# A change to a kernel

A Trainium2 kernel in raw Bass. Each change is traced through the code before it is run; then its result is given, and at the end why.

## The inputs

From the reference program:

~~~python
kernel_name = 'mk_dlrm_tower_d1_rec_r8_db43e5'
~~~

The reference program's inputs, by name, type and shape:

~~~text
r_dense_x: float32 [512, 128]
ids: int32 [512, 26]
tbl_0: float32 [1000, 128]
tbl_1: float32 [1250, 128]
tbl_2: float32 [1250, 128]
tbl_3: float32 [12500, 128]
tbl_4: float32 [1000, 128]
tbl_5: float32 [1250, 128]
tbl_6: float32 [12500, 128]
tbl_7: float32 [1000, 128]
tbl_8: float32 [125000, 128]
tbl_9: float32 [1250, 128]
tbl_10: float32 [1250, 128]
tbl_11: float32 [1000, 128]
tbl_12: float32 [1000, 128]
tbl_13: float32 [1000, 128]
tbl_14: float32 [1250, 128]
tbl_15: float32 [1000, 128]
tbl_16: float32 [12500, 128]
tbl_17: float32 [1000, 128]
tbl_18: float32 [12500, 128]
tbl_19: float32 [12500, 128]
tbl_20: float32 [1250, 128]
tbl_21: float32 [1250, 128]
tbl_22: float32 [12500, 128]
tbl_23: float32 [1000, 128]
tbl_24: float32 [1250, 128]
tbl_25: float32 [12500, 128]
W_top1: float32 [479, 512]
b_top1: float32 [512]
W_top2: float32 [512, 256]
b_top2: float32 [256]
W_top3: float32 [256, 1]
~~~

## The kernel

This version passes the check below.

~~~python
from contextlib import ExitStack
import numpy as np
import concourse.bass as bass
from concourse import mybir
P = 128
B = 512
D = 128
N_FIELDS = 26
N_SLOTS = 27
N1, N2 = 512, 256
TILES = B // P
Q = 4
G = P // Q
PAD = 32
ONEHOT = [0, 4, 7, 11, 12, 13, 15, 17, 23]
OH_CHUNKS = 8
OH_K = P
OH_ROWS = OH_K * OH_CHUNKS
GATHERED = [f for f in range(N_FIELDS) if f not in ONEHOT]
NG = len(GATHERED)
NO = len(ONEHOT)
SLOT_FIELD = [N_FIELDS] + GATHERED + ONEHOT
FULL_BANKS = (NG - 1) // 4
BANK_SLOTS = [range(4 * n + 1, 4 * n + 5) for n in range(FULL_BANKS)]
BANK_SLOTS += [slots for slots in (range(4 * FULL_BANKS + 1, NG), range(NG, NG + 1)) if slots]
NT = len(BANK_SLOTS)
TR_OUT = [(NT + 1) // 2, NT // 2]
DVE_CHUNKS = ((0, 1), (2, 3, 4))
SHARED = 5
SHARED_COLS = 192
ACT_COLS = (OH_CHUNKS - SHARED) * B - SHARED_COLS
WARM_UP = (4, 6)
WEIGHTS_AFTER = 3
TABLES = 2
WEIGHTS = 6 * 16
NJ = N_SLOTS - 1
SET_G = 4
SETS = G // SET_G
GRAM_BANKS = 3
RECTS = [(1, 2)] + [(j, 3) for j in range(3, N_SLOTS, 3)]
NC = 3
def rect_at(r):
    return sum(nj * (j0 + nj - 1) for j0, nj in RECTS[:r])
N_PACKED = rect_at(len(RECTS))
assert N_PACKED <= NC * P
ACT_RECTS_EARLY = [8, 7, 6]
ACT_RECTS_LATE = [5, 4]
EARLY_J = RECTS[6][0] - 1
ALU = mybir.AluOpType
ACT = mybir.ActivationFunctionType
F32 = mybir.dt.float32
F16 = mybir.dt.float16
F32R = mybir.dt.float32r
BF16 = mybir.dt.bfloat16
I32 = mybir.dt.int32
def tower(nc, dense, ids, ids_by_field, tables, w1_pairs, w1_dense, b1, w2, b2, w3, out):
    with ExitStack() as ctx:
        def sb(name, shape, dt=F32):
            return ctx.enter_context(nc.sbuf_tensor(name, shape, dt))
        def psum(name, shape):
            return ctx.enter_context(nc.psum_tensor(name, shape, F32))
        def sem(name):
            return ctx.enter_context(nc.semaphore(name))
        ids_sb = sb("ids_sb", [P, TILES, N_FIELDS], I32)
        dense_sb = sb("dense_sb", [P, TILES, D])
        rows = sb("rows", [P, TILES, NG, D])
        xt = sb("xt", [P, TILES, P, PAD])
        dense_t = sb("dense_t", [P, TILES, P])
        gram_sb = sb("gram_sb", [P, NJ, G])
        pairs = sb("pairs", [P, NJ, PAD])
        packed = sb("packed", [P, NC * P])
        pairs_t = sb("pairs_t", [P, NC, P])
        h1 = sb("h1", [P, N1 // P, P])
        h2 = sb("h2", [P, N2 // P, P])
        y_sb = sb("y_sb", [P, TILES])
        w1p_sb = sb("w1p_sb", [P, NC, N1])
        w1d_sb = sb("w1d_sb", [P, N1])
        w2_sb = sb("w2_sb", [P, N1 // P, N2])
        w3_sb = sb("w3_sb", [P, N2 // P])
        b1_sb = sb("b1_sb", [P, N1 // P])
        b2_sb = sb("b2_sb", [P, N2 // P])
        ident = sb("ident", [P, P])
        zeros = sb("zeros", [P, B], BF16)
        row_of = sb("row_of", [P, OH_CHUNKS], I32)
        field_of = sb("field_of", [NO, NO], I32)
        row_f = sb("row_f", [P, OH_CHUNKS])
        row_neg = sb("row_neg", [P, OH_CHUNKS])
        field_ids = sb("field_ids", [NO, B], I32)
        field_ids16 = sb("field_ids16", [NO, B], F16)
        select = sb("select", [NO, NO, OH_K], F16)
        distance = sb("distance", [P, ACT_COLS])
        onehot = sb("onehot", [P, 2, OH_CHUNKS, B], F32R)
        table = sb("table", [P, TABLES, OH_CHUNKS, D])
        high = sb("high", [P, 2, OH_CHUNKS, D], F32R)
        low = sb("low", [P, 2, OH_CHUNKS, D], F32R)
        tr_ps = [psum(f"tr_ps{i}", [P, 4, P]) for i in range(2)]
        gram_ps = [psum(f"gram_ps{i}", [P, 512]) for i in range(GRAM_BANKS)]
        act_ps = psum("act_ps", [P, 512])
        dve_ps = psum("dve_ps", [P, 512])
        top_ps = psum("top_ps", [P, 4, P])
        pick_ps = gram_ps[1:]
        ids_ps_dve = [dve_ps, gram_ps[0]]
        ids_ps_act = [act_ps[:], top_ps[:].rearrange("p c n -> p (c n)")]
        h1_ps = [act_ps[:, 0:P], act_ps[:, P:2 * P], dve_ps[:, 0:P], dve_ps[:, P:2 * P]]
        h1_ps_last = [act_ps[:, 0:P], tr_ps[1][:, 0, :], dve_ps[:, 0:P], tr_ps[0][:, 0, :]]
        h2_ps = [top_ps[:, 0, :], top_ps[:, 1, :]]
        h2_ps_last = [act_ps[:, 0:P], dve_ps[:, 0:P]]
        y_ps = top_ps[:, 2, 0:1]
        ids_in = sem("ids_in")
        dense_in = sem("dense_in")
        weights_in = sem("weights_in")
        field_ids_in = sem("field_ids_in")
        table_in = [sem(f"table_in{i}") for i in range(TABLES)]
        gathered = [[sem(f"gathered{t}_{n}") for n in range(NT)] for t in range(TILES)]
        zeros_ready = sem("zeros_ready")
        ident_zero = sem("ident_zero")
        ident_ready = sem("ident_ready")
        row_ready = sem("row_ready")
        pad_zero = sem("pad_zero")
        row_f_ready = sem("row_f_ready")
        row_neg_ready = sem("row_neg_ready")
        select_ready = sem("select_ready")
        ids16_ready = sem("ids16_ready")
        ids_spread = sem("ids_spread")
        distance_ready = sem("distance_ready")
        high_ready = sem("high_ready")
        onehot_dve = sem("onehot_dve")
        onehot_act = sem("onehot_act")
        low_ready = sem("low_ready")
        pick_done = sem("pick_done")
        pick_out = sem("pick_out")
        dense_ready = sem("dense_ready")
        dense_out = sem("dense_out")
        tr_ready = sem("tr_ready")
        tr_out_dve = sem("tr_out_dve")
        tr_out_act = sem("tr_out_act")
        gram_ready = sem("gram_ready")
        gram_out_dve = sem("gram_out_dve")
        gram_out_act = sem("gram_out_act")
        pairs_ready = sem("pairs_ready")
        packed_dve = sem("packed_dve")
        packed_act = sem("packed_act")
        back_ready = sem("back_ready")
        back_out_dve = sem("back_out_dve")
        back_out_act = sem("back_out_act")
        h1_ready = sem("h1_ready")
        h1_out_dve = sem("h1_out_dve")
        h1_out_act = sem("h1_out_act")
        h2_ready = sem("h2_ready")
        h2_out_dve = sem("h2_out_dve")
        h2_out_act = sem("h2_out_act")
        y_ready = sem("y_ready")
        y_out = sem("y_out")
        stored = sem("stored")
        block = ctx.enter_context(nc.Block())
        def gram_block(s, q):
            return gram_sb[PAD * q:PAD * q + NJ, :, s * SET_G:(s + 1) * SET_G]
        def gram_block_ps(s, q):
            v = gram_ps[s % GRAM_BANKS][PAD * q:PAD * q + NJ, 0:SET_G * Q * NJ].rearrange("i (g n) -> i g n", g=SET_G)
            return v[:, :, q * NJ:(q + 1) * NJ].rearrange("i g j -> i j g")
        def group_order(bank, w):
            return bank[:, 0:w, :].rearrange("d s (q g) -> d g q s", q=Q)
        def tile_slots(t, n):
            slots = BANK_SLOTS[n]
            return xt[:, t, :, slots[0]:slots[-1] + 1].rearrange("d (g q) s -> d g q s", q=Q)
        def rect(r):
            j0, nj = RECTS[r]
            ni = j0 + nj - 1
            to = packed[:, rect_at(r):rect_at(r) + nj * ni].rearrange("p (j i) -> p j i", j=nj)
            return to, pairs[:, j0 - 1:j0 - 1 + nj, 0:ni]
        @block.sync
        def _(sp):
            sp.dma_start(ids_sb[:], ids.rearrange("(p t) f -> p t f", t=TILES)).then_inc(ids_in, 16)
            for o, f in enumerate(ONEHOT):
                if o >= TABLES:
                    sp.wait_ge(low_ready, o - TABLES + 1)
                sp.dma_start(table[0:OH_K, o % TABLES], tables[f].rearrange("(p c) d -> p c d", c=OH_CHUNKS)
                             ).then_inc(table_in[o % TABLES], 16)
                if o == TABLES - 1:
                    sp.dma_start(dense_sb[:], dense.rearrange("(p t) d -> p t d", t=TILES)).then_inc(dense_in, 16)
                if o == WEIGHTS_AFTER:
                    sp.dma_start(w1p_sb[:], w1_pairs).then_inc(weights_in, 16)
                    sp.dma_start(w1d_sb[:], w1_dense).then_inc(weights_in, 16)
                    sp.dma_start(w2_sb[:], w2.rearrange("(c k) n -> k c n", k=P)).then_inc(weights_in, 16)
                    sp.dma_start(w3_sb[:], w3).then_inc(weights_in, 16)
                    sp.dma_start(b1_sb[:], b1).then_inc(weights_in, 16)
                    sp.dma_start(b2_sb[:], b2).then_inc(weights_in, 16)
            sp.wait_ge(y_out, TILES)
            sp.dma_start(out.rearrange("(p t) o -> p (t o)", t=TILES), y_sb[:]).then_inc(stored, 16)
            sp.wait_ge(stored, 16)
        @block.gpsimd
        def _(pool):
            pool.memset(ident[:], 0.0).then_inc(ident_zero, 1)
            pool.iota(field_of[:], pattern=[[OH_CHUNKS, NO]], base=0, channel_multiplier=0).then_inc(row_ready, 1)
            pool.iota(row_of[:], pattern=[[1, OH_CHUNKS]], base=0, channel_multiplier=OH_CHUNKS).then_inc(row_ready, 1)
            pool.wait_ge(ident_zero, 1)
            pool.affine_select(out=ident[:], in_=ident[:], compare_op=ALU.not_equal, fill=1.0, base=0,
                               pattern=[[-1, P]], channel_multiplier=1).then_inc(ident_ready, 1)
            pool.wait_ge(ids_in, 16)
            for t in range(TILES):
                for n in range(NT):
                    for s in BANK_SLOTS[n]:
                        f = SLOT_FIELD[s]
                        pool.indirect_dma_start(rows[:, t, s - 1, :], None, tables[f],
                                                bass.IndirectOffsetOnAxis(ids_sb[:, t, f:f + 1], 0)
                                                ).then_inc(gathered[t][n], 16)
        @block.scalar
        def _(act):
            act.dma_start(field_ids[:], ids_by_field).then_inc(field_ids_in, 16)
            def picked(o):
                act.wait_ge(pick_done, o + 1)
                act.activation(xt[:, :, :, NG + 1 + o], pick_ps[o % 2][:].rearrange("d (t p) -> d t p", t=TILES),
                               ACT.Copy).then_inc(pick_out, 1)
            def transposed(t, banks):
                for n in banks:
                    if n % 2 == 1:
                        act.wait_ge(tr_ready, t * NT + (n + 1))
                        act.activation(tile_slots(t, n), group_order(tr_ps[1], len(BANK_SLOTS[n])), ACT.Copy
                                       ).then_inc(tr_out_act, 1)
            def gram(t, sets=range(SETS)):
                for s in sets:
                    act.wait_ge(gram_ready, t * SETS + (s + 1))
                    for q in (0, 1):
                        last = act.activation(gram_block(s, q), gram_block_ps(s, q), ACT.Copy)
                    last.then_inc(gram_out_act, 1)
            def back(n):
                act.wait_ge(back_ready, n)
                act.activation(pairs_t[:, 0:NC - 1, :].rearrange("k c p -> k (c p)"), gram_ps[0][:, 0:(NC - 1) * P],
                               ACT.Copy).then_inc(back_out_act, 1)
            def first_layer(n):
                act.wait_ge(h1_ready, n * (N1 // P))
                for m in (0, 1):
                    act.activation(h1[:, m, :], h1_ps[m], ACT.Relu, bias=b1_sb[:, m:m + 1]).then_inc(h1_out_act, 1)
            def second_layer(n):
                act.wait_ge(h2_ready, n)
                for m in (0, 1):
                    last = act.activation(h2[:, m, :], h2_ps[m], ACT.Relu, bias=b2_sb[:, m:m + 1])
                last.then_inc(h2_out_act, 1)
            def third_layer(n):
                act.wait_ge(y_ready, n)
                act.activation(y_sb[:, bass.ds(n - 1, 1)], y_ps, ACT.Copy).then_inc(y_out, 1)
            def pack(n):
                act.wait_ge(pairs_ready, 2 * n)
                for r in ACT_RECTS_EARLY:
                    act.activation(*rect(r), ACT.Copy)
                act.wait_ge(pairs_ready, 2 * n + 1)
                for r in ACT_RECTS_LATE:
                    last = act.activation(*rect(r), ACT.Copy)
                last.then_inc(packed_act, 1)
            def step(t, third):
                if third:
                    transposed(t, (0, 1))
                pack(t)
                if third:
                    second_layer(t - 1)
                back(t)
                transposed(t, (2, 3))
                if third:
                    third_layer(t - 1)
                transposed(t, range(4, NT))
                first_layer(t)
                gram(t)
            def act_part(c):
                return (0, SHARED_COLS) if c == SHARED else ((c - SHARED) * B - SHARED_COLS, 0)
            def onehots(o):
                act.wait_ge(ids_spread, o + 1)
                if o:
                    act.wait_ge(onehot_act, o)
                for c in range(SHARED, OH_CHUNKS):
                    at, cols = act_part(c)
                    last = act.activation(distance[0:OH_K, at:at + B - cols], ids_ps_act[o % 2][0:OH_K, cols:], ACT.Abs,
                                          bias=row_neg[0:OH_K, c:c + 1])
                last.then_inc(distance_ready, 1)
                if o >= 2:
                    act.wait_ge(pick_done, o - 1)
                act.wait_ge(table_in[o % TABLES], 16 * (o // TABLES + 1))
                act.activation(high[0:OH_K, o % 2], table[0:OH_K, o % TABLES], ACT.Copy).then_inc(high_ready, 1)
                act.wait_ge(distance_ready, o + 1)
                act.activation(onehot[0:OH_K, o % 2].rearrange("k c b -> k (c b)")[:, OH_CHUNKS * B - ACT_COLS:],
                               distance[0:OH_K], ACT.Relu, scale=-1.0, bias=1.0).then_inc(onehot_act, 1)
            act.wait_ge(row_f_ready, 1)
            act.activation(row_neg[:], row_f[:], ACT.Copy, scale=-1.0).then_inc(row_neg_ready, 1)
            act.wait_ge(row_neg_ready, 1)
            for o in range(NO):
                if o == NO - 1:
                    transposed(0, (0, 1))
                onehots(o)
                if o >= 1:
                    picked(o - 1)
                if o == 2:
                    act.wait_ge(dense_ready, 1)
                    act.activation(xt[:, :, :, 0].rearrange("d t (g q) -> d t g q", q=Q),
                                   tr_ps[0][:, :, :].rearrange("d t (q g) -> d t g q", q=Q), ACT.Copy)
                    act.activation(dense_t[:], tr_ps[0][:, :, :], ACT.Copy).then_inc(dense_out, 1)
            transposed(0, range(2, NT))
            picked(NO - 1)
            transposed(1, (0, 1))
            act.wait_ge(pairs_ready, 1)
            gram(0)
            act.wait_ge(weights_in, WEIGHTS)
            step(1, False)
            with act.Fori(2, TILES) as t:
                step(t, True)
            pack(TILES)
            second_layer(TILES - 1)
            back(TILES)
            third_layer(TILES - 1)
            for k, m in enumerate((0, 1)):
                act.wait_ge(h1_ready, (TILES - 1) * (N1 // P) + 2 * k + 1)
                act.activation(h1[:, m, :], h1_ps_last[m], ACT.Relu, bias=b1_sb[:, m:m + 1]).then_inc(h1_out_act, 1)
            act.wait_ge(h2_ready, TILES)
            act.activation(h2[:, 0, :], h2_ps_last[0], ACT.Relu, bias=b2_sb[:, 0:1]).then_inc(h2_out_act, 1)
            third_layer(TILES)
        @block.vector
        def _(dve):
            dve.memset(zeros[:], 0.0).then_inc(zeros_ready, 1)
            dve.wait_ge(row_ready, 2)
            dve.tensor_copy(row_f[:], row_of[:]).then_inc(row_f_ready, 1)
            dve.wait_ge(row_f_ready, 1)
            dve.tensor_scalar(select[:], field_of[:].rearrange("k (o p) -> k o p", p=1
                                                               ).to_broadcast([NO, NO, OH_K]),
                              row_f[0:NO, 0:1], None, ALU.is_equal).then_inc(select_ready, 1)
            dve.wait_ge(field_ids_in, 16)
            dve.tensor_copy(field_ids16[:], field_ids[:]).then_inc(ids16_ready, 1)
            def transposed(t, banks):
                for n in banks:
                    if n % 2 == 0:
                        dve.wait_ge(tr_ready, t * NT + (n + 1))
                        dve.tensor_copy(tile_slots(t, n), group_order(tr_ps[0], len(BANK_SLOTS[n]))
                                        ).then_inc(tr_out_dve, 1)
            for o in range(NO):
                b = o % 2
                if o == NO - 1:
                    transposed(0, (0, 1))
                dve.wait_ge(ids_spread, o + 1)
                if o >= 2:
                    dve.wait_ge(pick_done, o - 1)
                for cs in DVE_CHUNKS:
                    shape = [OH_K, len(cs), B]
                    dve.tensor_tensor(onehot[0:OH_K, b, cs[0]:cs[-1] + 1],
                                      ids_ps_dve[b][0:OH_K].rearrange("k (c b) -> k c b", c=1).to_broadcast(shape),
                                      row_f[0:OH_K, cs[0]:cs[-1] + 1].rearrange("k (c b) -> k c b", b=1
                                                                                ).to_broadcast(shape),
                                      ALU.is_equal).then_inc(onehot_dve, 1)
                dve.tensor_scalar(onehot[0:OH_K, b, SHARED, 0:SHARED_COLS], ids_ps_dve[b][0:OH_K, 0:SHARED_COLS],
                                  row_f[0:OH_K, SHARED:SHARED + 1], None, ALU.is_equal).then_inc(onehot_dve, 1)
                if o < TILES:
                    dve.memset(xt[:, o, :, N_SLOTS:PAD], 0.0).then_inc(pad_zero, 1)
                dve.wait_ge(high_ready, o + 1)
                dve.tensor_tensor(low[0:OH_K, b], table[0:OH_K, o % TABLES], high[0:OH_K, b].bitcast(F32),
                                  ALU.subtract).then_inc(low_ready, 1)
            def gram(t, sets=range(SETS)):
                for s in sets:
                    dve.wait_ge(gram_ready, t * SETS + (s + 1))
                    for q in (2, 3):
                        last = dve.tensor_copy(gram_block(s, q), gram_block_ps(s, q))
                    last.then_inc(gram_out_dve, 1)
            def squares(n):
                dve.wait_ge(gram_out_act, n * SETS)
                dve.wait_ge(gram_out_dve, n * SETS)
                for j in (slice(EARLY_J, NJ), slice(0, EARLY_J)):
                    dve.transpose(pairs[:, j].rearrange("p j i -> p (j i)"), gram_sb[:, j].rearrange("p j g -> p (j g)")
                                  ).then_inc(pairs_ready, 1)
            def pack(n):
                dve.wait_ge(pairs_ready, 2 * n + 1)
                for r in range(len(RECTS)):
                    if r not in ACT_RECTS_EARLY + ACT_RECTS_LATE:
                        last = dve.tensor_copy(*rect(r))
                last.then_inc(packed_dve, 1)
            def back(n):
                dve.wait_ge(back_ready, n)
                dve.tensor_copy(pairs_t[:, NC - 1, :], gram_ps[1][:, 0:P]).then_inc(back_out_dve, 1)
            def first_layer(n):
                dve.wait_ge(h1_ready, n * (N1 // P))
                for m in (2, 3):
                    dve.tensor_scalar(h1[:, m, :], h1_ps[m], b1_sb[:, m:m + 1], 0.0, ALU.add, ALU.max
                                      ).then_inc(h1_out_dve, 1)
            transposed(0, range(2, NT))
            dve.memset(packed[:, N_PACKED:], 0.0)
            dve.memset(gram_sb[:], 0.0).then_inc(pairs_ready, 1)
            transposed(1, (0, 1))
            dve.wait_ge(pairs_ready, 1)
            gram(0)
            dve.wait_ge(weights_in, WEIGHTS)
            squares(1)
            pack(1)
            back(1)
            transposed(1, range(2, NT))
            first_layer(1)
            gram(1)
            with dve.Fori(2, TILES) as t:
                squares(t)
                pack(t)
                transposed(t, (0, 1))
                back(t)
                transposed(t, range(2, NT))
                first_layer(t)
                gram(t)
            squares(TILES)
            pack(TILES)
            back(TILES)
            for k, m in enumerate((2, 3)):
                dve.wait_ge(h1_ready, (TILES - 1) * (N1 // P) + 2 * k + 2)
                dve.tensor_scalar(h1[:, m, :], h1_ps_last[m], b1_sb[:, m:m + 1], 0.0, ALU.add, ALU.max
                                  ).then_inc(h1_out_dve, 1)
            dve.wait_ge(h2_ready, TILES + 1)
            dve.tensor_scalar(h2[:, 1, :], h2_ps_last[1], b2_sb[:, 1:2], 0.0, ALU.add, ALU.max
                              ).then_inc(h2_out_dve, 1)
        @block.tensor
        def _(pe):
            def spread(o):
                for ps in (ids_ps_dve[o % 2], ids_ps_act[o % 2]):
                    last = pe.matmul(ps[0:OH_K], select[:, o, :], field_ids16[:], start=True, stop=True)
                last.then_inc(ids_spread, 1)
            def pick(o, part):
                b = o % 2
                if part == 0:
                    if o >= 2:
                        pe.wait_ge(pick_out, o - 1)
                    pe.wait_ge(high_ready, o + 1)
                    weights = high[0:OH_K, b]
                else:
                    pe.wait_ge(low_ready, o + 1)
                    weights = low[0:OH_K, b]
                for c in range(OH_CHUNKS):
                    if part == 0:
                        if c < SHARED:
                            made = [c in cs for cs in DVE_CHUNKS].index(True) + 1
                        else:
                            made = len(DVE_CHUNKS) + 1
                            pe.wait_ge(onehot_act, o + 1)
                        pe.wait_ge(onehot_dve, (len(DVE_CHUNKS) + 1) * o + made)
                    last = pe.matmul(pick_ps[b][:], weights[:, c, :], onehot[0:OH_K, b, c, :],
                                     start=(c == 0 and part == 0), stop=(c == OH_CHUNKS - 1 and part == 1))
                if part == 1:
                    last.then_inc(pick_done, 1)
            def transposes(t, banks):
                for n in banks:
                    pe.wait_ge(gathered[t][n], 16 * len(BANK_SLOTS[n]))
                    out_of = (tr_out_dve, tr_out_act)[n % 2]
                    before = t * TR_OUT[n % 2] + n // 2
                    if before:
                        pe.wait_ge(out_of, before)
                    elif n == 0:
                        pe.wait_ge(dense_out, 1)
                    for s in BANK_SLOTS[n]:
                        last = pe.transpose(tr_ps[n % 2][:, s - BANK_SLOTS[n][0], :], rows[:, t, s - 1, :], ident[:])
                    last.then_inc(tr_ready, 1)
            def gram(t):
                pe.wait_ge(tr_out_dve, (t + 1) * TR_OUT[0])
                pe.wait_ge(tr_out_act, (t + 1) * TR_OUT[1])
                for s in range(SETS):
                    if s >= GRAM_BANKS:
                        pe.wait_ge(gram_out_act, t * SETS + s - GRAM_BANKS + 1)
                        pe.wait_ge(gram_out_dve, t * SETS + s - GRAM_BANKS + 1)
                    for k in range(SET_G):
                        g = s * SET_G + k
                        group = xt[:, t, Q * g:Q * (g + 1), :]
                        weights = group.rearrange("d q i -> d (q i)")[:, 0:(Q - 1) * PAD + NJ]
                        last = pe.matmul(gram_ps[s % GRAM_BANKS][0:(Q - 1) * PAD + NJ, k * Q * NJ:(k + 1) * Q * NJ],
                                         weights, group[:, :, 1:N_SLOTS], start=True, stop=True)
                    last.then_inc(gram_ready, 1)
            def dense_part(t, parts=range(N1 // P)):
                if t:
                    pe.wait_ge(h1_out_act, 2 * t)
                    pe.wait_ge(h1_out_dve, 2 * t)
                ps = h1_banks(t)
                for m in parts:
                    pe.matmul(ps[m], w1d_sb[:, m * P:(m + 1) * P], dense_t[:, t, :],
                              start=(m % 2 == 0 or t == TILES - 1), stop=False, skip_group_check=True)
            def back(t):
                pe.wait_ge(packed_act, t + 1)
                pe.wait_ge(packed_dve, t + 1)
                for c in range(NC):
                    last = pe.transpose(gram_ps[0][:, c * P:(c + 1) * P] if c < NC - 1 else gram_ps[1][:, 0:P],
                                        packed[:, c * P:(c + 1) * P], ident[:])
                last.then_inc(back_ready, 1)
            def h1_banks(t):
                return h1_ps_last if t == TILES - 1 else h1_ps
            def first_layer(t, parts):
                pe.wait_ge(back_out_act, t + 1)
                pe.wait_ge(back_out_dve, t + 1)
                for m in parts:
                    for c in range(NC):
                        last = pe.matmul(h1_banks(t)[m], w1p_sb[:, c, m * P:(m + 1) * P], pairs_t[:, c, :],
                                         start=False, stop=(c == NC - 1), skip_group_check=True)
                    last.then_inc(h1_ready, 1)
            def second_layer(t):
                if t:
                    pe.wait_ge(y_out, t)
                pe.wait_ge(h1_out_act, 2 * t + 2)
                pe.wait_ge(h1_out_dve, 2 * t + 2)
                for m in range(N2 // P):
                    for c in range(N1 // P):
                        last = pe.matmul(h2_ps[m], w2_sb[:, c, m * P:(m + 1) * P], h1[:, c, :],
                                         start=(c == 0), stop=(c == N1 // P - 1))
                last.then_inc(h2_ready, 1)
            def second_layer_last(t):
                pe.wait_ge(h1_out_act, 2 * t + 1)
                pe.wait_ge(h1_out_dve, 2 * t + 1)
                for c, m in ((0, 0), (0, 1), (2, 0), (2, 1), (1, 0), (3, 0), (1, 1), (3, 1)):
                    if c % 2 and m == 0:
                        pe.wait_ge((h1_out_act, h1_out_dve)[c // 2], 2 * t + 2)
                    last = pe.matmul(h2_ps_last[m], w2_sb[:, c, m * P:(m + 1) * P], h1[:, c, :],
                                     start=(c == 0), stop=(c == 3))
                    if c == 3:
                        last.then_inc(h2_ready, 1)
            def third_layer(t):
                pe.wait_ge(h2_out_act, t + 1)
                if t:
                    pe.wait_ge(y_out, t)
                for c in range(N2 // P):
                    if t == TILES - 1 and c == 1:
                        pe.wait_ge(h2_out_dve, 1)
                    last = pe.matmul(y_ps, h2[:, c, :], w3_sb[:, c:c + 1], start=(c == 0),
                                     stop=(c == N2 // P - 1))
                last.then_inc(y_ready, 1)
            pe.wait_ge(zeros_ready, 1)
            for _ in range(WARM_UP[0]):
                pe.matmul(tr_ps[1][:].rearrange("p s n -> p (s n)"), zeros[:, 0:P], zeros[:], start=True, stop=True)
            pe.wait_ge(select_ready, 1)
            pe.wait_ge(ids16_ready, 1)
            spread(0)
            for _ in range(WARM_UP[1]):
                pe.matmul(tr_ps[1][:].rearrange("p s n -> p (s n)"), zeros[:, 0:P], zeros[:], start=True, stop=True)
            spread(1)
            for o in range(NO - 1):
                pick(o, 0)
                if o + 2 < NO:
                    spread(o + 2)
                pick(o, 1)
                if o == NO - 3:
                    transposes(0, (0, 1))
                if o == NO - 2:
                    transposes(0, (2, 3))
                if o == 1:
                    pe.wait_ge(ident_ready, 1)
                    pe.wait_ge(dense_in, 16)
                    for t in range(TILES):
                        last = pe.transpose(tr_ps[0][:, t, :], dense_sb[:, t, :], ident[:])
                    last.then_inc(dense_ready, 1)
            pick(NO - 1, 0)
            transposes(0, range(4, NT))
            pick(NO - 1, 1)
            transposes(1, (0, 1))
            pe.wait_ge(pad_zero, TILES)
            pe.wait_ge(pick_out, NO)
            gram(0)
            for t in range(1, TILES):
                if t == 1:
                    pe.wait_ge(weights_in, WEIGHTS)
                    dense_part(0)
                    transposes(1, (2, 3))
                    back(0)
                else:
                    transposes(t, (0, 1))
                    dense_part(t - 1)
                    second_layer(t - 2)
                    back(t - 1)
                    transposes(t, (2, 3))
                    third_layer(t - 2)
                first_layer(t - 1, (0, 2))
                if t < TILES - 1:
                    transposes(t, range(4, NT))
                first_layer(t - 1, (1,))
                if t == TILES - 1:
                    transposes(t, range(4, NT))
                first_layer(t - 1, (3,))
                gram(t)
            second_layer(TILES - 2)
            dense_part(TILES - 1, (0, 2))
            back(TILES - 1)
            dense_part(TILES - 1, (1, 3))
            third_layer(TILES - 2)
            first_layer(TILES - 1, (0, 2, 1, 3))
            second_layer_last(TILES - 1)
            third_layer(TILES - 1)
def pair_row(i, j):
    a, b = sorted((SLOT_FIELD[i], SLOT_FIELD[j]))
    return a * (2 * N_SLOTS - a - 1) // 2 + (b - a - 1)
def kernel(**inputs):
    import concourse.bacc as bacc
    from concourse.bass_utils import run_bass_kernel_spmd as run
    a = {k: np.ascontiguousarray(v) for k, v in inputs.items()}
    w1 = a["W_top1"]
    n_pairs = N_SLOTS * (N_SLOTS - 1) // 2
    w1_pairs = np.zeros((P, NC, N1), w1.dtype)
    for r, (j0, nj) in enumerate(RECTS):
        for j in range(j0, j0 + nj):
            for i in range(j):
                c, k = divmod(rect_at(r) + (j - j0) * (j0 + nj - 1) + i, P)
                w1_pairs[k, c] = w1[pair_row(i, j)]
    laid = {
        "dense": a["r_dense_x"],
        "ids": a["ids"],
        "ids_by_field": np.ascontiguousarray(
            a["ids"].reshape(Q, G, TILES, N_FIELDS).transpose(3, 2, 1, 0).reshape(N_FIELDS, B)[ONEHOT]),
        "w1_pairs": w1_pairs,
        "w1_dense": np.ascontiguousarray(w1[n_pairs:]),
        "b1": np.ascontiguousarray(a["b_top1"].reshape(N1 // P, P).T),
        "w2": a["W_top2"],
        "b2": np.ascontiguousarray(a["b_top2"].reshape(N2 // P, P).T),
        "w3": np.ascontiguousarray(a["W_top3"].reshape(N2 // P, P).T),
    }
    for f in range(N_FIELDS):
        laid[f"table{f}"] = a[f"tbl_{f}"]
    for f in ONEHOT:
        rows = np.zeros((OH_ROWS, D), a[f"tbl_{f}"].dtype)
        rows[0:len(a[f"tbl_{f}"])] = a[f"tbl_{f}"]
        laid[f"table{f}"] = rows
    nc = bacc.Bacc("TRN2", target_bir_lowering=False, num_devices=1)
    ap = {k: nc.dram_tensor(k, v.shape, mybir.dt.from_np(v.dtype), kind="ExternalInput").ap() for k, v in laid.items()}
    out = nc.dram_tensor("y", (B, 1), F32, kind="ExternalOutput").ap()
    tower(nc, ap["dense"], ap["ids"], ap["ids_by_field"], [ap[f"table{f}"] for f in range(N_FIELDS)],
          ap["w1_pairs"], ap["w1_dense"], ap["b1"], ap["w2"], ap["b2"], ap["w3"], out)
    return run(nc, [laid], core_ids=[0]).results[0]["y"]
~~~

## The check

Each version is built for the chip and then run in the instruction-level simulator with its race detector on. The run must end, and the outputs must be finite and agree with the reference within bounds. A version can fail by a data race, a semaphore race, a deadlock, NaN or inf, wrong values, a read of memory that it has not written, or a refusal by the build. The simulator fills memory that was never written with NaN and refuses most reads of bytes that still belong to an earlier tile. The race detector takes semaphore waits and drains, with what follows from them, as order. Queue order serves between TensorE's matmuls and transposes, except in the row-tile case below; on another engine it does not order a compute instruction's write after an earlier compute instruction's read, whatever the distance. It also counts as data races, when nothing orders them, two engines on one PSUM bank and 32-partition quadrant, reads included; two matmuls from different row tiles of one tiling mode into one bank and quadrant; and two Pool instructions in which different Q7 cores both read or both write the same 16 partitions, the cores being counted from each operand's start partition. A wait on an engine's compute instruction covers its earlier compute instructions. Most reads of SBUF or PSUM bytes last written under another tensor's name are refused, padding included.

## Change 1, to the kernel above

~~~diff
--- before.py
+++ after.py
@@ -99,8 +99,7 @@
         dve_ps = psum("dve_ps", [P, 512])
         top_ps = psum("top_ps", [P, 4, P])
         pick_ps = gram_ps[1:]
-        ids_ps_dve = [dve_ps, gram_ps[0]]
-        ids_ps_act = [act_ps[:], top_ps[:].rearrange("p c n -> p (c n)")]
+        ids_ps = [dve_ps, gram_ps[0]]
         h1_ps = [act_ps[:, 0:P], act_ps[:, P:2 * P], dve_ps[:, 0:P], dve_ps[:, P:2 * P]]
         h1_ps_last = [act_ps[:, 0:P], tr_ps[1][:, 0, :], dve_ps[:, 0:P], tr_ps[0][:, 0, :]]
         h2_ps = [top_ps[:, 0, :], top_ps[:, 1, :]]
@@ -268,7 +267,7 @@
                     act.wait_ge(onehot_act, o)
                 for c in range(SHARED, OH_CHUNKS):
                     at, cols = act_part(c)
-                    last = act.activation(distance[0:OH_K, at:at + B - cols], ids_ps_act[o % 2][0:OH_K, cols:], ACT.Abs,
+                    last = act.activation(distance[0:OH_K, at:at + B - cols], ids_ps[o % 2][0:OH_K, cols:], ACT.Abs,
                                           bias=row_neg[0:OH_K, c:c + 1])
                 last.then_inc(distance_ready, 1)
                 if o >= 2:
@@ -338,11 +337,11 @@
                 for cs in DVE_CHUNKS:
                     shape = [OH_K, len(cs), B]
                     dve.tensor_tensor(onehot[0:OH_K, b, cs[0]:cs[-1] + 1],
-                                      ids_ps_dve[b][0:OH_K].rearrange("k (c b) -> k c b", c=1).to_broadcast(shape),
+                                      ids_ps[b][0:OH_K].rearrange("k (c b) -> k c b", c=1).to_broadcast(shape),
                                       row_f[0:OH_K, cs[0]:cs[-1] + 1].rearrange("k (c b) -> k c b", b=1
                                                                                 ).to_broadcast(shape),
                                       ALU.is_equal).then_inc(onehot_dve, 1)
-                dve.tensor_scalar(onehot[0:OH_K, b, SHARED, 0:SHARED_COLS], ids_ps_dve[b][0:OH_K, 0:SHARED_COLS],
+                dve.tensor_scalar(onehot[0:OH_K, b, SHARED, 0:SHARED_COLS], ids_ps[b][0:OH_K, 0:SHARED_COLS],
                                   row_f[0:OH_K, SHARED:SHARED + 1], None, ALU.is_equal).then_inc(onehot_dve, 1)
                 if o < TILES:
                     dve.memset(xt[:, o, :, N_SLOTS:PAD], 0.0).then_inc(pad_zero, 1)
@@ -409,9 +408,8 @@
         @block.tensor
         def _(pe):
             def spread(o):
-                for ps in (ids_ps_dve[o % 2], ids_ps_act[o % 2]):
-                    last = pe.matmul(ps[0:OH_K], select[:, o, :], field_ids16[:], start=True, stop=True)
-                last.then_inc(ids_spread, 1)
+                pe.matmul(ids_ps[o % 2][0:OH_K], select[:, o, :], field_ids16[:], start=True, stop=True
+                          ).then_inc(ids_spread, 1)
             def pick(o, part):
                 b = o % 2
                 if part == 0:
~~~

### Trace

1. The diff, hunk by hunk.
 - Hunk 1 replaces `ids_ps_dve = [dve_ps, gram_ps[0]]` and `ids_ps_act = [act_ps, top_ps]` with one list, `ids_ps = [dve_ps, gram_ps[0]]`. `act_ps` and `top_ps` remain allocated.
 - Hunk 2: in scalar `onehots(o)`, the Abs activations read `ids_ps[o % 2][0:OH_K, cols:]` instead of `act_ps`/`top_ps`.
 - Hunk 3: the vector `tensor_tensor` and `tensor_scalar` read `ids_ps[b]`, the same banks as before under a new name.
 - Hunk 4: `spread(o)` issues one matmul into `ids_ps[o % 2]` and increments `ids_spread` by 1, instead of two matmuls with the increment on the second.

2. Shapes and legality. `ids_ps[o % 2]` is a tensor handle of [P, 512] fp32. The ScalarE slice `[0:128, cols:]` has width 512 for c = 6 and 7, and for c = SHARED = 5 `act_part` gives (0, 192), hence columns 192..511, width 320. The destination `distance[:, at:at + B - cols]` has width 320 at 0, then 512 at 320 and at 832; ACT_COLS = 3*512-192 = 1344 = 832+512. The widths match, and ScalarE may read fp32 PSUM. The matmul output is 512 fp32 columns, one bank. `.then_inc` on the matmul result is the form used elsewhere.

3. The value read. `spread(o)` writes the broadcast ids into all 128 partitions and 512 columns of `ids_ps[o%2]`. The old code wrote the same product into both banks. The ScalarE data is therefore the same, and the bytes are written before the read: `act.wait_ge(ids_spread, o + 1)` follows the matmul's increment. No unwritten read arises here.

4. Semaphore counts. `ids_spread` rises once per o, to 9 in all, as before. Both `act.wait_ge(ids_spread, o + 1)` and `dve.wait_ge(ids_spread, o + 1)` keep their values. No wait loses its increment, so nothing in this hunk adds a hang.

5. Are the two readers of one bank ordered? At o = 0, ScalarE does `act.wait_ge(ids_spread, 1)`, then, since o is 0, goes straight to three activations reading `dve_ps`, partitions 0..127. VectorE does `dve.wait_ge(ids_spread, 1)`, and `if o >= 2` does not apply, so it goes straight to `tensor_tensor` reading `dve_ps`, partitions 0..127, for chunks 0 and 1, then 2, 3 and 4, then the `tensor_scalar` over columns 0..191.
 The same bank and all four 32-partition quadrants are touched by two engines.

6. Search for an ordering edge at o = 0. Before its Abs reads ScalarE has waited on `row_f_ready`, `row_neg_ready` and `ids_spread`. VectorE increments `row_f_ready` long before the reads, so it orders only VectorE's instructions up to that earlier copy. Before its reads VectorE has waited on `row_ready`, `row_f_ready`, `field_ids_in` and `ids_spread`. None of these is raised by ScalarE's Abs activations; `field_ids_in` comes from the DMA that ScalarE issued. `distance_ready` is waited on only by ScalarE itself. VectorE's `high_ready` wait stands after its `ids_ps` reads. ScalarE never waits on `onehot_dve`. So no edge exists in either direction.

7. Does reads against reads count? The Trainium skill's page "PSUM — Partial Sum Buffer" states that two engines on the same bank and quadrant at once raise `PSUM_COLLISION`, ScalarE read with VectorE read included, and that the readers mostly get wrong data. The check names the same pair as a data race, "reads included". Disjoint columns do not help: columns 192.. against 0..191 for chunk 5 still lie in one bank, and the `tensor_tensor` reads all 512 columns anyway.

8. Is the overlap real in time as well? Both engines are released by the same increment of `ids_spread`. VectorE's first `tensor_tensor` covers 2*512 = 1024 elements per partition at about one per cycle, roughly a microsecond, and ScalarE's first Abs starts in that window provided `row_neg` is ready. `row_neg` depends only on `row_f`, while `ids_spread` needs also `select` and `ids16`. ScalarE is thus likely parked at the wait already.

9. A middle trip, o = 4, bank `dve_ps`. VectorE waits for `ids_spread` 5 and `pick_done` 3. ScalarE waits for `ids_spread` 5 and `onehot_act` 4. PE issues `spread(4)` after `pick(2, 0)`. `pick_done` 3 is raised by `pick(2, 1)`, which does not depend on ScalarE's reads for o = 4. Again the two reads are unordered. On the last trip, o = 8, the same holds: `pick_done` 7 and `onehot_act` 8 give no edge between the o = 8 reads.

10. Rewrites of the bank. `spread(o + 2)` overwrites `ids_ps[o%2]` after `pick(o, 0)`. In that pick, PE has waited for `onehot_act` o+1, which follows ScalarE's wait on `distance_ready` o+1 and thus its Abs reads, and for `onehot_dve` 4*o+4, which follows the last VectorE read. Write-after-read is covered for both readers: for o = 0, `onehot_act` 1 and `onehot_dve` 4 come before `spread(2)`.

11. Later uses. `gram_ps[0]` is next written by `gram(0)`, after PE has passed `pick(NO - 1, 0)`; its last ids use is o = 7, covered likewise. `dve_ps` holds o = 8, read by both engines before the waits in `pick(8, 0)` are met; `dense_part(0)` writes it later in PE order. `act_ps` and `top_ps` are now first written by `dense_part(0)` with `start=True` for m = 0, and by `second_layer` with start at c = 0. In `act_ps`, m = 1 has `start=False` for t = 0, after m = 0 has cleared the whole bank, so its columns are overwritten. The loss of the earlier spread writes leaves no stale accumulation.

12. Weighing. Values, counts, and write-after-read hold in program logic. The first fault met is at o = 0: the ScalarE Abs and the VectorE `tensor_tensor` both read `dve_ps` in all quadrants with only the common `ids_spread` wait behind them. No schedule gives them an order, and the race detector counts the pair. The forecast is a data race of the PSUM bank kind.

Verdict before the run: it fails with a data race (chance of passing: 2 in 100).

### Result

The version failed with a data race.

~~~text
PsumBankConflict: PSUM bank conflict (core 0): Activation READ(dve_ps) and the earlier DVE READ(dve_ps) both use PSUM bank 6, partitions 0-31, and nothing orders them: the earlier instruction is DVE instruction #7 and engine Activation is only synchronized with DVE instructions through #4.
Prior Instruction I-615 : DVE TensorScalarPtr out=[dt.float32r@onehot_set+2560:[[8192, 128], [1, 192]]] in=[dt.float32@dve_ps_set:[[512, 128], [1, 192]], dt.float32@row_f_set+5:[[8, 128], [1, 1]]] op0=AluOpType.is_equal reverse0=False op1=AluOpType.bypass reverse1=False apply_transpose=False is_tensor_scalar_addr=False is_scalar_tensor_tensor=False is_tensor_tensor_scan=False negate_second_output=False  update:S[onehot_dve]++1
Current Instruction I-300 : ACT Activation wait:S[ids_spread]>=1 out=[dt.float32@distance_set:[[1344, 128], [1, 320]]] in=[dt.float32@dve_ps_set+192:[[512, 128], [1, 320]], dt.float32@row_neg_set+5:[[8, 128], [1, 1]], 1, 0] func=ActivationFunctionType.Abs 
~~~

## Trying a fix

Steps 6 and 7 found it: "through #4" is the ids16 copy raising `ids16_ready`, while DVE #7 is the `SHARED` `tensor_scalar`, columns 0 to 191 of `dve_ps`, against the Abs from column 192. DVE must wait for `distance_ready` before reading.

~~~diff
--- before.py
+++ after.py
@@ -333,4 +333,5 @@
                     transposed(0, (0, 1))
                 dve.wait_ge(ids_spread, o + 1)
+                dve.wait_ge(distance_ready, o + 1)
                 if o >= 2:
                     dve.wait_ge(pick_done, o - 1)
~~~

The increment of `distance_ready` sits on the last of the three Abs reads, so all VectorE reads of trip o follow them in both banks. The next Abs on that bank follows `spread(o + 2)`, which follows `onehot_dve`. The new risk is a wait cycle, but the Abs of trip o needs only VectorE work up to trip o - 2. The count rises by one per trip on ScalarE alone. A pass is likely. Chance of passing: 94 in 100.

The patched version passed the check.

The pass confirms that waiting for `distance_ready` o + 1 orders the two readers of both banks without a deadlock. It does not show the effect of overlapping reads, as neither version was run on a chip. The "must" of the try is too strict: the two readers need an order, and one in which ScalarE waits for VectorE's reads would serve the rule as well; that was not run. The patch cures the fault and keeps the single matmul; it gives up the overlap of ScalarE's Abs reads with VectorE's reads in each trip. `dve.wait_ge(ids_spread, o + 1)` is now implied.

## Why change 1 failed

The rule, in the check and the PSUM page, goes by bank and quadrant, reads included. The passing kernel gave ScalarE its own copy in `act_ps` or `top_ps`.

A chip would be harmed when the reads overlap, which is likely since one increment frees both: that page measured ScalarE read against VectorE read as raising `PSUM_COLLISION`, mostly with wrong data. This kernel was not run on one.

The trace in hindsight. Steps 5 to 7 decided it.

Step 10 is false in "`onehot_dve` 4*o+4" and "`onehot_dve` 4": `DVE_CHUNKS` has two entries, so `(len(DVE_CHUNKS) + 1) * o + made` ends at 3*o+3, which is 3 for o = 0. The write-after-read conclusion stands, since that count still follows the last VectorE read, and the patched version rests on it too.

The failing run settles that reads of disjoint columns in one bank are counted as a conflict. Step 8's overlap in time rests on an estimate and was not run.

To carry over. When a change merges per-engine PSUM copies into one bank and quadrant, look for an order between the readers themselves; a wait each has on the common producer gives none, and disjoint columns do not separate them.
